# A change to a kernel

A Trainium2 kernel in raw Bass. Each change is traced through the code before it is run; then its result is given, and at the end why.

## The inputs

From the reference program:

~~~python
kernel_name = 'mk_conv_attn_hybrid_d2_conv_nchw384_bd3b13'
~~~

The reference program's inputs, by name, type and shape:

~~~text
x: float32 [8, 384, 32, 32]
L0_conv_norm_w: float32 [384]
L0_conv_in_proj_w: float32 [768, 384]
L0_conv_conv1d_w: float32 [384, 4]
L0_conv_conv1d_b: float32 [384]
L0_conv_x_proj_w: float32 [56, 384]
L0_conv_dt_proj_w: float32 [384, 24]
L0_conv_dt_proj_b: float32 [384]
L0_conv_A_log: float32 [384, 16]
L0_conv_D_param: float32 [384]
L0_conv_out_proj_w: float32 [384, 384]
L0_conv_scale_mod: float32 [1]
L0_conv_dw_w: float32 [384, 3, 3]
L0_conv_dw_b: float32 [384]
L0_conv_res_scale: float32 [1]
L1_attn_Wq: float32 [384, 384]
L1_attn_bq: float32 [384]
L1_attn_Wk: float32 [384, 384]
L1_attn_bk: float32 [384]
L1_attn_Wv: float32 [384, 384]
L1_attn_bv: float32 [384]
L1_attn_Wo: float32 [384, 384]
L1_attn_bo: float32 [384]
L1_ffn_c_fc_1: float32 [1536, 32]
L1_ffn_c_fc_2: float32 [1, 12]
L1_ffn_c_proj_1: float32 [32, 1536]
L1_ffn_c_proj_2: float32 [12, 1]
~~~

## The kernel

This version passes the check below. Parts that the changes do not touch are left out, as marked.

~~~python
from contextlib import ExitStack
import concourse.bass as bass
from concourse import mybir
F32 = mybir.dt.float32
BF16 = mybir.dt.bfloat16
ALU = mybir.AluOpType
ACT = mybir.ActivationFunctionType
AX = mybir.AxisListType.X
NB, C, HH, WW = 8, 384, 32, 32
L = HH * WW
KT = C // 128
HALF = L // 2
NS = 16
NTAP = 4
RANK = 24
NH, DH = 6, 64
QT = L // 128
FF = 1536
NF = FF // 128
KI = 32
WP = WW + 2
UP = L + 2 * (NTAP - 1)
ROWS = 2 * NS * KT
DROWS = NS * KT
VK = KT - 1
NG2 = 2 * NS
# ... lines 27 to 33 stand in the diff
NV = V_A + NS
GROUPS = []
for _h in range(0, NH, 2):
    for _g in (_h, _h + 1):
# ... lines 38 to 42 left out
NG = len(GROUPS)
NPJ = 20
FGRP = 3
NFG = NF // FGRP
# ... lines 47 to 82 left out
def hybrid_block(nc, x, chan, scal, k128, k32, w_in, w_x, w_dt, w_out, wq, wk, wv, wo, fc1, fc2, pr1, pr2, kept, bc_rows, out):
    with ExitStack() as ctx:
        def sb(name, shape, dt=F32):
            return ctx.enter_context(nc.sbuf_tensor(name, shape, dt))
        def sem(name):
            return ctx.enter_context(nc.semaphore(name))
# ... lines 89 to 112 left out
        zs = sb("zs", [128, KT, L])
        hb = [sb(f"hb{i}", [128, L]) for i in range(NHB)]
# ... lines 115 to 120 left out
        early = c_row[0][:, 0:256]
        xa = sb("xa", [128, KT, L])
# ... lines 123 to 128 left out
        xr_a, xr_b, xr_rest = pt[:, 0:HALF].bitcast(BF16), pt[:, HALF:L].bitcast(BF16), prob
# ... lines 130 to 144 left out
        lnx_of = [xn1, xn2]
# ... lines 146 to 152 left out
        pB = ctx.enter_context(nc.psum_tensor("pB", [128, 4, HALF], F32))
        pBC = [pB[:, 2 * i:2 * i + 2, :].rearrange("p b t -> p (b t)") for i in range(2)]
        pW = ctx.enter_context(nc.psum_tensor("pW", [128, 4, HALF], F32))
# ... lines 156 to 160 left out
        first_in, eps_set = sem("first_in"), sem("eps_set")
        consts_in, prep_act, prep_dve, prep_pe, prep_pool, fc_split = (
            sem(n) for n in ("consts_in", "prep_act", "prep_dve", "prep_pe", "prep_pool", "fc_split"))
        kept_set, xn_in, win_in, out_dma, kept_in = (
            sem(n) for n in ("kept_set", "xn_in", "win_in", "out_dma", "kept_in"))
        kept_add = [sem(f"kept_add{k}") for k in range(KT)]
        pad_zero, sq_ready, ms_ready, ms_log, rstd_ready, xn_ready, ip_ready, ip_evac = (
            sem(n) for n in ("pad_zero", "sq_ready", "ms_ready", "ms_log", "rstd_ready", "xn_ready", "ip_ready",
                             "ip_evac"))
        dw_step, tap_ready, tap_added, sig_ready, loc_ready, cd_ready, cv_ready, uc_ready, uc1_raw, uc1_ready, zs_ready = (
            sem(n) for n in ("dw_step", "tap_ready", "tap_added", "sig_ready", "loc_ready", "cd_ready", "cv_ready",
                             "uc_ready", "uc1_raw", "uc1_ready", "zs_ready"))
        xd_ready, xd_evac, yd_ready = (sem(n) for n in ("xd_ready", "xd_evac", "yd_ready"))
        dt_ready, sum_ready, sp_abs, sp_exp, sp_ready, delta_ready, du_ready = (
            sem(n) for n in ("dt_ready", "sum_ready", "sp_abs", "sp_exp", "sp_ready", "delta_ready", "du_ready"))
        skip_added = sem("skip_added")
# ... lines 177 to 182 stand in the diff
        q_in, k_in, v_in, op_in, o_in = (sem(n) for n in ("q_in", "k_in", "v_in", "op_in", "o_in"))
        pad_e, pad_o, qp_ready = (sem(n) for n in ("pad_e", "pad_o", "qp_ready"))
        yz_ready, op_ready, xa_ready = (sem(n) for n in ("yz_ready", "op_ready", "xa_ready"))
        ln_mean, ln_xc, ln_sq, ln_var, ln_log, ln_rs, ln_xn = (
            sem(n) for n in ("ln_mean", "ln_xc", "ln_sq", "ln_var", "ln_log", "ln_rs", "ln_xn"))
        pj_ready, pj_evac, s_ready, nmax_ready, p_ready, tr_ready, pt_ready, pv_done, rinv_ready, ctx_ready = (
# ... lines 189 to 194 stand in the diff
                             "x2_ready"))
        LOG_EXP = "natural_log_exp_and_others"
        def at(per, b, n):
            v = b * per + n
            return max(v, 0) if isinstance(v, int) else v
        def alone(b):
            return isinstance(b, int) and b == NB
        def scores_bank(b, n):
            return pBC[0] if alone(b) and n % 2 else pS
        def prob_bank(b, half):
            return pBC[1][:, half * HALF:(half + 1) * HALF] if alone(b) else pW[:, 2 + half, :]
        def halves(b, g):
            return (0, 1) if alone(b) or g % 2 == 0 else (1, 0)
        def value_bank(b, g):
            return pW[:, 3 if alone(b) else 2 + g % 2, :]
        def hidden_bank(b, g):
            return pB if alone(b) and (g + g // NFG) % 2 else pW
        def out_bank(t):
            return pW[:, (t + 2) % 4, :]
        def norms(b):
            return min(b + 2, NB) if isinstance(b, int) else b + 2
        def evacs(b):
            return 12 * NB if isinstance(b, int) and b >= NB - 1 else at(12, b + 1, 6)
        def ring(b):
            return 4 if alone(b) else 2
        def proj_bank(b, n):
            return pW[:, (n + 2) % 4 if alone(b) else n % 2, :]
        def proj_tile(n):
            return (n % KT, n // KT) if n < 6 else ((n - 14) // 2, n % 2)
        def wo_bank(n):
            return pW[:, n % 2 if n < 4 else n - 2, :]
        def prepares(b):
            return not (isinstance(b, int) and b >= NB - 1)
        def latest(b):
            return min(b, NB - 1) if isinstance(b, int) else b
# ... lines 230 to 237 left out
        def landed(r):
            return 16 * (r // KT + 1)
# ... lines 240 to 245 left out
        def _(sp):
# ... lines 247 to 278 left out
            def beside_rows(kind, n, b, more):
# ... lines 280 to 290 left out
                elif (kind, n) == ("scores", LAST[NH - 2] + 2):
                    sp.wait_ge(s_ready, at(NG, a, LAST[NH - 2] + 1))
                    load_weight(o_w, wo, o_in)
                elif (kind, n) == ("ctx_t", 0) and not alone(b) and not more:
                    sp.wait_ge(s_ready, at(NG, a, NG))
                    load_weight(k_w, wk, k_in)
                elif (kind, n) == ("ctx_t", 5) and more:
                    sp.wait_ge(ct_evac, at(6, a, 6))
                    sp.dma_start(ip_w, w_in.rearrange("(k p) e -> p k e", p=128)).then_inc(win_in, 16)
                elif (kind, n) == ("wo", 5) and not alone(b) and not more:
                    sp.wait_ge(wo_ready, at(6, a, 6))
                    load_weight(v_w, wv, v_in)
# ... lines 303 to 308 stand in the diff
            def iteration(b, layer0, layer1, more):
                if layer0:
                    sp.dma_start(kept[b], x[b]).then_inc(kept_set, 16)
# ... lines 312 to 314 left out
                    for g in range(2, NG2 + 2):
# ... lines 316 to 322 left out
                        if g == NS + 2 and more and not layer1:
                            sp.wait_ge(m1_done, at(ROWS, b, DROWS))
                            load_next(b + 1)
                        for r in range(KT * (g - 2), KT * (g - 1)):
                            for kind, n in beside(r, layer1, more):
                                beside_rows(kind, n, b, more)
                    sp.wait_ge(da_ready, at(ROWS, b, ROWS))
# ... lines 330 to 332 left out
                    if not more:
                        sp.wait_ge(op_ready, at(6, b, 6))
                        load_weight(q_w, wq, q_in)
                else:
                    for kind, n in ALONE:
# ... lines 338 to 344 stand in the diff
            sp.wait_ge(kept_in, 16 * NB)
            sp.wait_ge(q_in, 16 * NB)
            sp.wait_ge(k_in, 16 * NB)
            sp.wait_ge(v_in, 16 * NB)
            sp.wait_ge(op_in, 16 * NB)
            sp.wait_ge(o_in, 16 * NB)
        NFIRST, NCONST = 16 * 7, 16 * 8
        @block.tensor
        def _(pe):
# ... lines 354 to 362 left out
            def project(bank, w, cols, src, toks, done):
                for k in range(KT):
                    mm = pe.matmul(bank, w[:, k, cols], src[:, k, toks], start=(k == 0), stop=(k == KT - 1))
                mm.then_inc(done, 1)
            def in_project(b, lo, hi):
                for t in range(lo, hi):
# ... lines 369 to 379 left out
                    for k in range(KT):
                        mm = pe.matmul(bank, ip_w[:, k, 128 * m:128 * m + 128],
# ... lines 382 to 384 left out
            def causal(b, d, lo, hi):
                pe.wait_ge(cd_ready, (3 if b == 0 else 3 * b) if isinstance(b, int) else at(3, b, 0))
                for i in range(lo, hi):
# ... lines 388 to 400 left out
                    for j in range(NTAP):
                        off = (j if d == 0 else 2 * (NTAP - 1) - j) + c * HALF
                        mm = pe.matmul(pW[:, 2 + i % 2 if d else (i + 3) % 4, :], cd[m][:, 128 * j:128 * j + 128],
                                       up[:, m, off:off + HALF], start=(j == 0), stop=(j == NTAP - 1))
                    mm.then_inc(cv_ready, 1)
            def steps_in(b, d):
# ... lines 407 to 410 left out
                for c in range(2):
                    for k in range(KT):
                        mm = pe.matmul(pW[0:56, 2 * d + c, :], xp_w[:, k, :], uc[d][:, k, c * HALF:(c + 1) * HALF],
                                       start=(k == 0), stop=(k == KT - 1))
                mm.then_inc(xd_ready, 1)
            def out_project(b, lo, hi):
                for t in range(lo, hi):
                    m, c = t % KT, t // KT
                    if t == 0:
                        pe.wait_ge(yz_ready, at(3, b, 3))
                        pe.wait_ge(op_in, at(16, b, 16))
                        pe.wait_ge(x2_ready, at(2, b, 0))
                    if t < 4 and not (isinstance(b, int) and b == NB - 1):
                        pe.wait_ge(delta_ready, at(6, b + 1, 1 + t // 2))
                    elif t >= 4:
                        pe.wait_ge(xa_ready, at(6, b, t - 3))
                    project(out_bank(t), op_w, slice(128 * m, 128 * m + 128), zs,
                            slice(c * HALF, (c + 1) * HALF), op_ready)
            def average(bank, src, toks, done):
                for k in range(KT):
                    mm = pe.matmul(bank, ones_c, src[:, k, toks], start=(k == 0), stop=(k == KT - 1))
                mm.then_inc(done, 1)
            def step_size(b, d, k):
# ... lines 434 to 441 left out
                for c in range(2):
                    mm = pe.matmul(dt_bank[g][:, c * HALF:(c + 1) * HALF], dt_w[d][:, 128 * k:128 * k + 128],
                                   dtr[d][:, c * HALF:(c + 1) * HALF], start=True, stop=True)
                mm.then_inc(dt_ready, 1)
            def scores(b, n):
# ... lines 447 to 449 left out
                if alone(b):
                    pe.wait_ge(m2_done, at(ROWS, a, ROWS))
                    if n >= 2:
                        pe.wait_ge(p_ready, at(NG, a, n - 1))
                elif n:
                    pe.wait_ge(p_ready, at(NG, a, n))
                for h, i, c0 in GROUPS[n]:
# ... lines 457 to 464 left out
                    mm = pe.matmul(bank[:, end - 128:end], ident_bf[:, :], causal_bf[:, :], start=False, stop=True)
                mm.then_inc(s_ready, 1)
            def transpose_prob(b, g):
                a = b - 1
                pe.wait_ge(p_ready, at(NG, a, g + 1))
                for n, half in enumerate(halves(b, g)):
                    if g:
                        pe.wait_ge(pt_ready, at(2 * NG, a, 2 * g))
                    if g and n and not alone(b):
                        pe.wait_ge(ctx_ready, at(NG, a, g))
                    for j in range(4):
# ... lines 476 to 481 stand in the diff
                    causal(b, 1, n, n + 1)
                elif kind == "step_x":
                    steps_in(b, 1)
# ... lines 485 to 497 stand in the diff
                        average(pW[:, c, :], sq_of[n], slice(c * HALF, (c + 1) * HALF), ln_var)
                elif kind == "proj":
                    if n == 0:
# ... lines 501 to 505 left out
                    pe.wait_ge(ln_xn, at(2, a, 1 if n < (KT if alone(b) else 1) else 2))
# ... lines 507 to 513 left out
                    else:
                        j = n - 6
                        for k in range(KT):
                            mm = pe.matmul(bank[:, 0:C], xn1[:, k, 128 * j:128 * j + 128], v_w[:, k, :],
                                           start=(k == 0), stop=(k == KT - 1))
                        mm.then_inc(pj_ready, 1)
# ... lines 520 to 530 left out
                elif kind == "values":
                    if n:
                        g = n - 1
                        if alone(b):
                            pe.wait_ge(ctx_ready, at(NG, a, g))
                        for m, half in enumerate(halves(b, g)):
                            pe.wait_ge(pt_ready, at(2 * NG, a, 2 * g + 1 + m))
                            part = [(t, h, j, c0 + 128 * j) for t, (h, i, c0) in enumerate(GROUPS[g])
                                    for j in range(i + 1) if (c0 + 128 * j) // HALF == half]
                            for q, (t, h, j, col) in enumerate(part):
                                mm = pe.matmul(value_bank(b, g)[:, DH * t:DH * t + DH], pt[:, col:col + 128],
                                               vtok[:, j, DH * h:DH * h + DH], start=(m == 0 and q == 0),
                                               stop=(m == 1 and q == len(part) - 1))
                        mm.then_inc(pv_done, 1)
                elif kind == "ctx_t":
                    m, c = n % KT, n // KT
                    pe.wait_ge(ctx_ready, at(NG, a, NG))
                    if n >= 4:
                        pe.wait_ge(ct_evac, at(6, a, n - 3))
                    for j in range(4):
                        mm = pe.transpose(pW[:, (n + 2) % 4, 128 * j:128 * j + 128],
                                          ctxk[:, 4 * c + j, 128 * m:128 * m + 128], ident)
# ... lines 553 to 558 stand in the diff
                    if n in (2, 3):
                        pe.wait_ge(wo_add, at(6, a, n - 1))
                    elif n >= 4 and prepares(b):
                        pe.wait_ge(ms_log, at(1, b + 1, 1))
                    project(wo_bank(n), o_w, slice(128 * m, 128 * m + 128), ctxT,
                            slice(c * HALF, (c + 1) * HALF), wo_ready)
                elif kind == "mlp_in":
                    for c in range(2):
                        pe.wait_ge(ln_xc, at(4, a, 3 + c))
                        if prepares(b):
                            pe.wait_ge(ip_evac, at(12, b + 1, 1 + c))
                        for k in range(KT):
                            mm = pe.matmul(pW[:, 2 + c, :], kin_w[:, k, :],
                                           xn2[:, k, c * HALF:(c + 1) * HALF], start=(k == 0), stop=(k == KT - 1))
                        mm.then_inc(xr_ready, 1)
                elif kind == "mlp":
                    c, q = n // (NFG + 1), n % (NFG + 1)
                    g = c * NFG + q
# ... lines 577 to 583 stand in the diff
                            pe.wait_ge(p_ready, at(NG, a, NG))
                            pe.wait_ge(pt_ready, at(2 * NG, a, 2 * NG))
                            if g >= 2:
                                pe.wait_ge(h_ready, at(2 * NFG, a, g if g == NFG else g - 1))
                        elif g:
                            pe.wait_ge(h_ready, at(2 * NFG, a, g))
                        if q == (1 if alone(b) else 0) and c:
                            pe.wait_ge(x2_ready, at(2, a, c))
                        for f in range(FGRP):
                            ft = FGRP * q + f
                            pe.matmul(bank[:, f, :], fc_bf[:, 128 * ft:128 * ft + 128], xr_a[:, toks],
                                      start=True, stop=False)
                            mm = pe.matmul(bank[:, f, :], fc_bf[0:2 * KI, 128 * ft:128 * ft + 128],
                                           xr_b[0:2 * KI, toks], start=False, stop=True)
                        mm.then_inc(fc_ready, 1)
                    if not alone(b):
                        if q < NFG:
# ... lines 601 to 603 left out
                    if q >= 1:
                        pe.wait_ge(h_ready, at(2 * NFG, a, g))
                        if q == 1 and c:
                            pe.wait_ge(r_evac, at(2, a, c))
                        for f in range(FGRP):
                            ft = FGRP * (q - 1) + f
                            mm = pe.matmul(pW[0:KI, 3, :], pr_w[:, ft, :], hid[:, (g - 1) % 2, f, :],
                                           start=(ft == 0), stop=(ft == NF - 1))
                        mm.then_inc(r_done, 1)
                elif kind == "mlp_out":
                    toks = slice(n * HALF, (n + 1) * HALF)
                    for m in range(KT):
                        pe.matmul(pW[:, m, :], ident, xa[:, m, toks], start=True, stop=False)
# ... lines 617 to 623 stand in the diff
                    pe.wait_ge(xd_evac, at(4, b + 1, 0))
                    pe.wait_ge(sq_ready, at(3, b + 1, 3))
                    for c in range(2):
                        average(pW[:, 2 + c, :], xsq, slice(c * HALF, (c + 1) * HALF), ms_ready)
                elif kind == "next_in":
                    if n in (2, 3):
                        pe.wait_ge(xr_raw, at(2, b - 1, n - 1))
                    in_project(b + 1, n, n + 1)
            def iteration(b, layer0, layer1, more):
                if layer0:
# ... lines 634 to 645 left out
                    if layer1:
                        out_project(b - 1, 0, 6)
                    in_project(b, 6, 12)
                    for r, d, n, k in rows():
# ... lines 650 to 656 stand in the diff
            samples(pe, iteration)
        @block.scalar
        def _(act):
            def prepare():
# ... lines 661 to 664 left out
                act.copy(ident_bf[:, :], ident)
                act.copy(causal_bf[:, :], early[:, 0:128]).then_inc(prep_act, 1)
            def narrow_copies(b, d):
                act.wait_ge(xd_ready, at(2, b, d + 1))
                bank = pT if d else pS
                act.copy(bc_raw[d], bank[0:32, :]).then_inc(xd_evac, 1)
                act.copy(dtr[d][0:RANK, :], bank[32:56, :]).then_inc(xd_evac, 1)
            def soft_abs(b, d, k):
                if d == 0:
                    act.wait_ge(delta_ready, at(6, b, 0))
                    act.wait_ge(y_in[(2, 0, 1)[k]], at(YIN, b, 0))
                elif k:
                    act.wait_ge(sum_ready, at(3, b, k))
                else:
                    act.wait_ge(kept_add[2], at(16, b, 16))
                act.wait_ge(dt_ready, at(6, b, 3 * d + k + 1))
                act.activation(soft[d][k][:, :], dt_bank[KT * d + k][:, :], ACT.Abs).then_inc(sp_abs, 1)
# ... lines 682 to 722 left out
            def gates(b, lo, hi):
                for k in BRANCH[lo:hi]:
                    if k < VK:
                        act.wait_ge(dw_step, at(9 * VK, b, 9 * (k + 1)))
                    else:
                        act.wait_ge(tap_added, at(8, b, 8))
                    act.activation(taps[k], taps[k], ACT.Sigmoid).then_inc(sig_ready, 1)
# ... lines 730 to 776 left out
            def item(kind, n, b, early):
# ... lines 778 to 797 left out
                elif kind == "step_copy" and not early:
                    act.wait_ge(du_ready, at(6, b, 4 + n))
                    act.wait_ge(xa_ready, at(6, b, 0))
                    act.copy(delta[1][:, n, :], dt_bank[KT + n][:, :]).then_inc(delta_ready, 1)
                elif kind == "ln_var" and early:
                    for c in range(2):
                        if n == 0:
                            act.wait_ge(du_ready, at(6, latest(b), 3))
                        else:
                            act.wait_ge(m1_done, at(ROWS, latest(b), DROWS))
                        act.wait_ge(ln_xc, at(4, a, 2 * n + c + 1))
# ... lines 809 to 814 stand in the diff
                        act.activation(bank, bank, ACT.Ln, bias=eps5).then_inc(ln_log, inc)
                        act.wait_ge(ln_log, at(4, a, 2 * n + c))
                        act.activation(bank, bank, ACT.Exp, scale=-0.5).then_inc(ln_rs, inc)
                elif (kind, n) == ("proj", 17) and early:
                    pad_query(b, 0)
                elif kind == "proj" and not early:
                    act.wait_ge(pj_ready, at(NPJ, a, n + 1))
                    act.wait_ge(ln_var, at(4, a, 2))
                    if n >= 14 and n % 2 == 0 and not alone(b):
                        act.wait_ge(skip_added, at(KT, b, skips_to(n // 2 - 7)))
                    bank = proj_bank(b, n)
                    if n < 6 or n >= 14:
                        m, c = proj_tile(n)
                        toks = slice(c * HALF, (c + 1) * HALF)
# ... lines 829 to 835 left out
                elif kind == "scores" and early:
                    if n == 0:
                        act.wait_ge(bc_out[0], at(16, latest(b), 16))
                        act.wait_ge(bc_out[1], at(16, latest(b), 16))
# ... lines 840 to 844 left out
                elif kind == "values" and early:
                    if n:
                        g = n - 1
                        for m, half in enumerate(halves(b, g)):
                            act.wait_ge(tr_ready, at(2 * NG, a, 2 * g + m + 1))
                            if g:
                                act.wait_ge(pv_done, at(NG, a, g))
                            act.copy(pt[:, half * HALF:(half + 1) * HALF], prob_bank(b, half)).then_inc(pt_ready, 1)
                    if n < NG:
                        act.wait_ge(nmax_ready, at(NG, a, n + 1))
                        if n:
                            act.wait_ge(tr_ready, at(2 * NG, a, 2 * n))
                        if n >= 2:
                            act.wait_ge(ctx_ready, at(NG, a, n - 1))
# ... lines 859 to 866 left out
                elif kind == "values" and not early and n == NG:
                    scale_ctx(b, NG - 1)
                elif kind == "ctx_t" and not early:
                    m, c = n % KT, n // KT
# ... lines 871 to 886 stand in the diff
                    c, q = n // (NFG + 1), n % (NFG + 1)
                    g = c * NFG + q
                    if q < NFG:
                        act.wait_ge(fc_ready, at(2 * NFG, a, g + 1))
                        if g >= 2:
                            act.wait_ge(r_done, at(2 * NFG, a, g - 1))
                        act.activation(hid[:, g % 2, :, :], hidden_bank(b, g)[:, 0:FGRP, :], ACT.Gelu).then_inc(h_ready, 1)
                        if not alone(b):
                            act.preload_act_table_set(LOG_EXP)
                    else:
# ... lines 897 to 904 stand in the diff
                    act.wait_ge(pv_done, at(NG, b, 0))
                    for k in range(KT):
                        act.activation(xsq[:, k, :], xnext[:, k, :], ACT.Square).then_inc(sq_ready, 1)
                elif kind == "next_rstd" and not early:
                    act.wait_ge(ms_ready, at(2, b + 1, 2))
                    act.wait_ge(tr_ready, at(2 * NG, b, 0))
# ... lines 911 to 915 left out
            def iteration(b, layer0, layer1, more):
                if layer0:
                    if isinstance(b, int) and b == 0:
                        act.preload_act_table_set(LOG_EXP)
# ... lines 920 to 923 left out
                            copy_u(0, t)
                        act.wait_ge(prep_dve, 2)
                    for i in range(6):
# ... lines 927 to 940 stand in the diff
                        act.wait_ge(fc_split, 5)
                    for k in range(2):
                        skip(b, 0, k)
                    for r, d, n, k in rows():
                        for kind, i in beside(r, layer1, more):
                            item(kind, i, b, True)
                        if r + 1 < ROWS:
                            decay(b, r + 1)
                        for kind, i in beside(r, layer1, more):
# ... lines 950 to 957 left out
        def _(dve):
# ... lines 959 to 961 left out
            def split_hidden():
# ... lines 963 to 965 left out
                dve.tensor_tensor(fc_raw, fc_raw, fc_bf[:, :], ALU.subtract).then_inc(fc_split, 1)
# ... lines 967 to 1000 left out
            def times_u1(b, k):
                dve.wait_ge(sum_ready, at(3, b, k + 1))
                dve.wait_ge(yd_ready, at(6, b, 6))
                dve.tensor_tensor(du[1][:, k, :], dt_bank[KT + k][:, :], uc[1][:, k, :], ALU.mult).then_inc(du_ready, 1)
            def times_u(b, k):
                dve.wait_ge(delta_ready, at(6, b, k + 1))
                dve.wait_ge(m1_done, at(ROWS, b, 0))
                dve.tensor_tensor(du[0][:, k, :], delta[0][:, k, :], uc[0][:, k, :], ALU.mult).then_inc(du_ready, 1)
            def depthwise(b, k):
                for j in range(9):
# ... lines 1011 to 1014 left out
                    if j == 0:
                        dve.wait_ge(xn_ready, at(3, b, 3))
                        dve.wait_ge(m2_done, at(ROWS, b, k - 1))
                        dve.tensor_scalar(acc, win, w, vec[:, k, V_DWB:V_DWB + 1], ALU.mult, ALU.add)\
                           .then_inc(dw_step, 1)
                    else:
                        dve.wait_ge(dw_step, at(9 * VK, b, step))
                        dve.scalar_tensor_tensor(out=acc, in0=win, scalar=w, in1=acc, op0=ALU.mult,
                                                 op1=ALU.add).then_inc(dw_step, 1)
            def local(b, k):
                dve.wait_ge(sig_ready, at(KT, b, BRANCH.index(k) + 1))
                for i in range(KT):
                    dve.wait_ge(y_in[i], at(YIN, b, 0))
                dve.scalar_tensor_tensor(out=gate[k].rearrange("p (h w) -> p h w", w=WW),
                                         in0=taps[k].rearrange("p (h w) -> p h w", w=WW), scalar=rs_col,
# ... lines 1030 to 1039 stand in the diff
                dve.wait_ge(op_ready, at(6, b, t + 1))
                dve.wait_ge(kept_in, at(16, b, 16))
                dve.wait_ge(out_dma, at(16, b, 0))
                dve.scalar_tensor_tensor(out=xa[:, m, toks], in0=out_bank(t), scalar=g_col,
                                         in1=xres[:, m, toks], op0=ALU.mult, op1=ALU.add).then_inc(xa_ready, 1)
            def scan_row(b, r, n, k, d):
                dve.wait_ge(da_ready, at(ROWS, b, r + 1))
                dve.wait_ge(m1_done, at(ROWS, b, r + 1))
                buf = pBC[r % 2][:, :]
                dve.tensor_tensor_scan(flow(d, buf), flow(d, buf), flow(d, hb[r % NHB][:, :]), 0.0,
                                       ALU.mult, ALU.add).then_inc(scan_done, 1)
            def output_row(b, r, n, k, d):
                g = NS * d + n
                if k == 0:
                    dve.wait_ge(c_in[g % 2], at(16 * NS, b, 16 * (g // 2 + 1)))
# ... lines 1055 to 1060 stand in the diff
                    finish(a, n)
                elif kind == "step_sum" and not early:
# ... lines 1063 to 1078 stand in the diff
                        dve.wait_ge(ln_rs, at(4, a, 2 * n + c + 1))
                        dve.tensor_tensor(lnx_of[n][:, :, toks], lnx_of[n][:, :, toks],
                                          pW[:, c:c + 1, :].broadcast_to([128, KT, HALF]), ALU.mult)\
                           .then_inc(ln_xn, 1)
                elif kind == "values" and early and n < NG:
                    dve.wait_ge(s_ready, at(NG, a, n + 1))
                    if n >= 2:
                        dve.wait_ge(p_ready, at(NG, a, n - 1))
# ... lines 1087 to 1091 left out
                elif (kind == "scores" and early == (n not in CROWDED) and n >= 2
                      or kind == "values" and not early and n == NG):
                    g = n - 2 if kind == "scores" else n - 1
                    st, nt = 2 * (g % 2), len(GROUPS[g])
                    dve.wait_ge(p_ready, at(NG, a, g + 1))
                    if g >= 2:
                        dve.wait_ge(ctx_ready, at(NG, a, g - 1))
                    dve.reciprocal(stat[:, 2, st:st + nt], stat[:, 1, st:st + nt]).then_inc(rinv_ready, 1)
# ... lines 1100 to 1118 stand in the diff
                       .then_inc(xr_step, 1)
                elif kind == "next_norm" and not early:
                    dve.wait_ge(wo_ready, at(6, b, 0))
# ... lines 1122 to 1127 left out
                    for k in range(KT):
                        dve.scalar_tensor_tensor(out=xnp[:, k, 1:1 + HH, 1:1 + WW],
# ... lines 1130 to 1132 left out
                                                 op0=ALU.mult, op1=ALU.mult).then_inc(xn_ready, 1)
            def iteration(b, layer0, layer1, more):
                if layer0:
# ... lines 1136 to 1147 left out
                    for r, d, n, k in rows():
                        for kind, i in beside(r, layer1, more):
# ... lines 1150 to 1154 left out
                            times_u(b, 2)
                        for kind, i in beside(r, layer1, more):
                            item(kind, i, b, False)
# ... lines 1158 to 1163 stand in the diff
                        item(kind, i, b, True)
                        item(kind, i, b, False)
            for b in range(NB + 1):
                iteration(b, b < NB, b > 0, b < NB - 1)
        @block.gpsimd
        def _(pool):
# ... lines 1170 to 1172 left out
            def diagonals():
                for m in range(KT):
                    pool.tensor_tensor(cd[m].rearrange("p (j e) -> p j e", j=NTAP),
                                       ident.unsqueeze(1).broadcast_to([128, NTAP, 128]),
                                       vec[:, m, V_CW:V_CW + NTAP].unsqueeze(2).broadcast_to([128, NTAP, 128]),
                                       ALU.mult).then_inc(cd_ready, 1)
# ... lines 1179 to 1200 left out
            def gated(b):
                for k in range(KT):
                    pool.wait_ge(y_in[k], at(YIN, b, YIN))
                    pool.wait_ge(zs_ready, at(3, b, k + 1))
                    pool.tensor_tensor(zs[:, k, :], y[:, k, :], zs[:, k, :], ALU.mult).then_inc(yz_ready, 1)
            def keep_local(b, k):
                pool.wait_ge(loc_ready, at(KT, b, BRANCH.index(k) + 1))
                pool.dma_start(kept[b][128 * k:128 * k + 128, :], gate[k], accum_op=ALU.add).then_inc(kept_add[k], 16)
            def input_row(b, r):
# ... lines 1210 to 1217 left out
                if r >= NHB:
                    pool.wait_ge(y_in[(r - NHB) % KT], at(YIN, b, landed(r - NHB)))
                pool.tensor_tensor(hb[r % NHB][:, :], du[d][:, k, :], b_row[g % 2][:, :], ALU.mult)\
                    .then_inc(m1_done, 1)
            def sum_row(b, r):
                k = r % KT
                pool.wait_ge(m2_done, at(ROWS, b, r + 1))
                if r == SKIP[k]:
                    pool.wait_ge(yd_ready, at(6, b, KT + skips_to(k)))
                    pool.tensor_tensor(hb[r % NHB][:, :], hb[r % NHB][:, :], skip_row[k], ALU.add).then_inc(skip_added, 1)
                    pool.wait_ge(skip_added, at(KT, b, skips_to(k)))
                if r < KT:
                    pool.wait_ge(yd_ready, at(6, b, 3))
# ... lines 1231 to 1236 stand in the diff
                    if layer1:
                        gated(b - 1)
                    pool.wait_ge(kept_set, at(16, b, 16))
                    for r in range(ROWS):
                        for kind, i in beside(r, layer1, more):
                            item(kind, i, b, more)
# ... lines 1243 to 1252 stand in the diff
            for b in range(NB + 1):
                iteration(b, b < NB, b > 0, b < NB - 1)
def constants():
# ... lines 1256 to 1261 left out
    k32 = np.zeros((KI, 2 * C), np.float32)
# ... lines 1263 to 1273 left out
    at = {n[8:]: np.asarray(v) for n, v in inputs.items() if n.startswith("L1_attn_")}
# ... lines 1275 to 1305 left out
~~~

## The check

Each version is built for the chip and then run in the instruction-level simulator with its race detector on. The run must end, and the outputs must be finite and agree with the reference within bounds. A version can fail by a data race, a semaphore race, a deadlock, NaN or inf, wrong values, a read of memory that it has not written, or a refusal by the build. The simulator fills memory that was never written with NaN and refuses most reads of bytes that still belong to an earlier tile.

## Change 1, to the kernel above

~~~diff
--- before.py
+++ after.py
@@ -27,7 +27,7 @@
 NHB = 5
 YIN = 16 * 2 * NS
 LAG = 2
-TAPS = (0, 3, 4, 6, 7, 8, 8)
+TAPS = (0, 3, 3, 4, 5, 6, 6)
 BRANCH = (0, 2, 1)
 (V_NW, V_CB, V_DTB, V_D, V_DWB, V_BQ, V_BK, V_BV, V_BO) = range(9)
 V_CW, V_DW, V_A = 9, 13, 22
@@ -177,6 +177,7 @@
         da_ready, m1_done, scan_done, m2_done = (
             sem(n) for n in ("da_ready", "m1_done", "scan_done", "m2_done"))
         y_in = [sem(f"y_in{k}") for k in range(KT)]
+        y_added = [sem(f"y_added{k}") for k in range(KT)]
         bc_out = [sem(f"bc_out{d}") for d in range(2)]
         b_in = [sem(f"b_in{i}") for i in range(2)]
         c_in = [sem(f"c_in{i}") for i in range(2)]
@@ -189,6 +190,7 @@
             sem(n) for n in ("pj_ready", "pj_evac", "s_ready", "nmax_ready", "p_ready", "tr_ready", "pt_ready",
                              "pv_done", "rinv_ready", "ctx_ready"))
         ct_ready, ct_evac, wo_ready, wo_add = (sem(n) for n in ("ct_ready", "ct_evac", "wo_ready", "wo_add"))
+        fo_part, x2_part = sem("fo_part"), sem("x2_part")
         xr_raw, xr_scaled = sem("xr_raw"), sem("xr_scaled")
         xr_ready, xr_step, fc_ready, h_ready, r_done, r_evac, fo_ready, x2_ready = (
             sem(n) for n in ("xr_ready", "xr_step", "fc_ready", "h_ready", "r_done", "r_evac", "fo_ready",
@@ -303,6 +305,14 @@
                 elif (kind, n) == ("scores", 16) and more:
                     sp.wait_ge(m1_done, at(ROWS, b, DROWS))
                     load_next(b + 1)
+                elif (kind, n) == ("mlp_add", 0) and alone(b):
+                    sp.wait_ge(x2_ready, at(2, a, 1))
+                    sp.dma_start(out[a].rearrange("(k p) t -> p k t", p=128)[:, :, 0:HALF], xa[:, :, 0:HALF])\
+                      .then_inc(out_dma, 16)
+                elif (kind, n) == ("mlp_add", 1) and alone(b):
+                    for m in range(KT):
+                        sp.wait_ge(x2_part, m + 1)
+                        sp.dma_start(out[a][128 * m:128 * m + 128, HALF:L], xa[:, m, HALF:L]).then_inc(out_dma, 16)
                 elif (kind, n) == ("mlp_add", 1):
                     sp.wait_ge(x2_ready, at(2, a, 2))
                     sp.dma_start(out[a].rearrange("(k p) t -> p k t", p=128), xa[:, :, :]).then_inc(out_dma, 16)
@@ -338,7 +348,7 @@
                         beside_rows(kind, n, b, more)
             for b in range(NB + 1):
                 iteration(b, b < NB, b > 0, b < NB - 1)
-            sp.wait_ge(out_dma, 16 * NB)
+            sp.wait_ge(out_dma, 16 * (NB + KT))
             sp.wait_ge(win_in, 16 * (NB - 1))
             sp.wait_ge(xn_in, 16 * NB)
             sp.wait_ge(kept_set, 16 * NB)
@@ -476,6 +486,13 @@
                         mm = pe.transpose(prob_bank(b, half)[:, 128 * j:128 * j + 128],
                                           prob[:, half * HALF + 128 * j:half * HALF + 128 * j + 128], ident)
                     mm.then_inc(tr_ready, 1)
+            def mean(a, n, c):
+                if n == 0:
+                    pe.wait_ge(xa_ready, at(6, a, 3 * c + 3))
+                    pe.wait_ge(ip_evac, at(12, latest(a + 1), 12))
+                else:
+                    pe.wait_ge(wo_add, at(6, a, 3 * c + 3))
+                average(pW[:, c, :], xa, slice(c * HALF, (c + 1) * HALF), ln_mean)
             def item(kind, n, b):
                 a = b - 1
                 if kind == "conv":
@@ -485,13 +502,8 @@
                 elif kind == "step_in":
                     step_size(b, 1, n)
                 elif kind == "ln_mean":
-                    for c in range(2):
-                        if n == 0:
-                            pe.wait_ge(xa_ready, at(6, a, 3 * c + 3))
-                            pe.wait_ge(ip_evac, at(12, latest(b), 12))
-                        else:
-                            pe.wait_ge(wo_add, at(6, a, 3 * c + 3))
-                        average(pW[:, c, :], xa, slice(c * HALF, (c + 1) * HALF), ln_mean)
+                    for c in range(1 if alone(b) else 0, 2):
+                        mean(a, n, c)
                 elif kind == "ln_var":
                     for c in range(2):
                         pe.wait_ge(ln_sq, at(4, a, 2 * n + c + 1))
@@ -553,6 +565,8 @@
                     mm.then_inc(ct_ready, 1)
                 elif kind == "wo":
                     m, c = n % KT, n // KT
+                    if n == 5 and alone(b):
+                        mean(a, 1, 0)
                     if n == 0:
                         pe.wait_ge(o_in, at(16, a, 16))
                     pe.wait_ge(ct_evac, at(6, a, 6 if n >= 2 else n + 3))
@@ -577,7 +591,7 @@
                     def hidden(g):
                         c, q, bank = g // NFG, g % NFG, hidden_bank(b, g)
                         toks = slice(c * HALF, (c + 1) * HALF)
-                        pe.wait_ge(xr_step, at(5, a, 5))
+                        pe.wait_ge(xr_step, at(5, a, 10 if alone(b) and c else 5))
                         if g == 0:
                             pe.wait_ge(ip_evac, evacs(b))
                         if alone(b):
@@ -617,7 +631,10 @@
                     pe.wait_ge(r_evac, at(2, a, n + 1))
                     for m in range(KT):
                         mm = pe.matmul(pW[:, m, :], kout_w[:, 128 * m:128 * m + 128], rr[:, toks], start=False, stop=True)
-                    mm.then_inc(fo_ready, 1)
+                        if alone(b) and n:
+                            mm.then_inc(fo_part, 1)
+                    if not (alone(b) and n):
+                        mm.then_inc(fo_ready, 1)
                 elif kind == "next_mean":
                     pe.wait_ge(ct_evac, at(6, b - 1, 6))
                     pe.wait_ge(delta_ready, at(6, b + 1, 0))
@@ -650,7 +667,9 @@
                         for kind, i in beside(r, layer1, more):
                             item(kind, i, b)
                     if not more:
-                        out_project(b, 0, 6)
+                        out_project(b, 0, 5)
+                        mean(b, 0, 0)
+                        out_project(b, 5, 6)
                 else:
                     for kind, i in ALONE:
                         item(kind, i, b)
@@ -809,6 +828,8 @@
                         toks = slice(c * HALF, (c + 1) * HALF)
                         act.activation(sq_of[n][:, :, toks], lnx_of[n][:, :, toks], ACT.Square).then_inc(ln_sq, 1)
                 elif kind == "ln_rs" and not early:
+                    if alone(b):
+                        act.preload_act_table_set(LOG_EXP)
                     for bank, c in [(pW[:, 0, :], 1), (pW[:, 1, :], 2)] if alone(b) else [(pS, 2)]:
                         inc = 1 if alone(b) else 2
                         act.wait_ge(ln_var, at(4, a, 2 * n + c))
@@ -871,16 +892,26 @@
                     act.wait_ge(ct_ready, at(6, a, n + 1))
                     act.activation(ctxT[:, m, c * HALF:(c + 1) * HALF], pW[:, (n + 2) % 4, :], ACT.Identity,
                                    bias=vec[:, m, V_BV:V_BV + 1]).then_inc(ct_evac, 1)
+                elif kind == "mlp_raw" and not early and alone(b):
+                    act.wait_ge(pv_done, at(NG, a, NG))
+                    for c in range(2):
+                        toks = slice(c * HALF, (c + 1) * HALF)
+                        act.wait_ge(xr_ready, at(2, a, c + 1))
+                        act.copy(xr_rest[:, toks], pW[:, 2 + c, :]).then_inc(xr_raw, 1)
+                        act.wait_ge(xr_scaled, at(2, a, c + 1))
+                        act.copy(xr_a[:, toks], xr_rest[:, toks]).then_inc(xr_step, 1)
+                        act.wait_ge(xr_step, at(5, a, 5 * c + 2))
+                        act.copy(xr_b[:, toks], xr_rest[:, toks]).then_inc(xr_step, 1)
                 elif kind == "mlp_raw" and not early:
                     act.wait_ge(pv_done, at(NG, a, NG))
                     act.wait_ge(xn_ready, at(3, norms(b), 0))
                     for c in range(2):
                         act.wait_ge(xr_ready, at(2, a, c + 1))
                         act.copy(xr_rest[:, c * HALF:(c + 1) * HALF], pW[:, 2 + c, :]).then_inc(xr_raw, 1)
-                elif kind == "mlp_cast" and early:
+                elif kind == "mlp_cast" and early and not alone(b):
                     act.wait_ge(xr_scaled, at(2, a, 2))
                     act.copy(xr_a, xr_rest[:, :]).then_inc(xr_step, 1)
-                elif kind == "mlp_low" and early:
+                elif kind == "mlp_low" and early and not alone(b):
                     act.wait_ge(xr_step, at(5, a, 2))
                     act.copy(xr_b, xr_rest[:, :]).then_inc(xr_step, 1)
                 elif kind == "gelu" and not early or kind == "mlp" and n % (NFG + 1) == NFG and not early:
@@ -897,8 +928,13 @@
                         act.wait_ge(r_done, at(2 * NFG, a, g))
                         act.copy(rr[:, c * HALF:(c + 1) * HALF], pW[0:KI, 3, :]).then_inc(r_evac, 1)
                 elif kind == "mlp_add" and not early:
-                    act.wait_ge(fo_ready, at(2, a, n + 1))
-                    act.copy(xa[:, :, n * HALF:(n + 1) * HALF], pW[:, 0:3, :]).then_inc(x2_ready, 1)
+                    if alone(b) and n:
+                        for m in range(KT):
+                            act.wait_ge(fo_part, m + 1)
+                            act.copy(xa[:, m, HALF:L], pW[:, m, :]).then_inc(x2_part, 1)
+                    else:
+                        act.wait_ge(fo_ready, at(2, a, n + 1))
+                        act.copy(xa[:, :, n * HALF:(n + 1) * HALF], pW[:, 0:3, :]).then_inc(x2_ready, 1)
                 elif kind == "next_square" and early:
                     act.wait_ge(xn_in, at(16, b + 1, 16))
                     act.wait_ge(du_ready, at(6, b, 3) if not isinstance(b, int) or b >= 0 else 0)
@@ -927,14 +963,17 @@
                         tap_row_of(b, TAPS[i], TAPS[i + 1])
                         silu_u(b, i)
                     tap_row_of(b, TAPS[6], 9)
-                    gates(b, 0, 2)
+                    gates(b, 0, 1)
                     narrow_copies(b, 0)
+                    gates(b, 1, 2)
+                    soft_abs(b, 0, 0)
                     gates(b, 2, 3)
                     act.preload_act_table_set(LOG_EXP)
                     for k in range(KT):
                         if k == 2:
                             decay(b, 0)
-                        soft_abs(b, 0, k)
+                        if k:
+                            soft_abs(b, 0, k)
                         soft_exp(b, 0, k)
                         soft_log(b, 0, k)
                     if isinstance(b, int) and b == 0:
@@ -1030,10 +1069,13 @@
                                          in1=xnp[:, k, 1:1 + HH, 1:1 + WW], op0=ALU.mult, op1=ALU.mult)\
                    .then_inc(loc_ready, 1)
             def last_gated(b):
-                for k in range(KT):
-                    dve.wait_ge(y_in[k], at(YIN, b, YIN))
-                    dve.wait_ge(zs_ready, at(3, b, k + 1))
-                    dve.tensor_tensor(zs[:, k, :], y[:, k, :], zs[:, k, :], ALU.mult).then_inc(yz_ready, 1)
+                k, r = KT - 1, ROWS - 1
+                dve.wait_ge(m2_done, at(ROWS, b, ROWS))
+                dve.wait_ge(y_in[k], at(YIN, b, landed(r) - 16))
+                dve.tensor_tensor(y[:, k, :], y[:, k, :], hb[r % NHB][:, :], ALU.add).then_inc(y_added[k], 1)
+                dve.wait_ge(y_added[k], 1)
+                dve.wait_ge(zs_ready, at(3, b, k + 1))
+                dve.tensor_tensor(zs[:, k, :], y[:, k, :], zs[:, k, :], ALU.mult).then_inc(yz_ready, 1)
             def finish(b, t):
                 m, c = t % KT, t // KT
                 toks = slice(c * HALF, (c + 1) * HALF)
@@ -1055,6 +1097,15 @@
                 dve.wait_ge(scan_done, at(ROWS, b, r + 1))
                 dve.tensor_tensor(hb[r % NHB][:, :], pBC[r % 2][:, :], c_row[g % 2][:, :], ALU.mult)\
                    .then_inc(m2_done, 1)
+            def centre(b, n, c):
+                toks = slice(c * HALF, (c + 1) * HALF)
+                if n == 0:
+                    dve.wait_ge(ip_ready, at(12, latest(b), 12))
+                else:
+                    dve.wait_ge(xn_ready, at(3, norms(b), 0))
+                dve.wait_ge(ln_mean, at(4, b - 1, 2 * n + c + 1))
+                dve.tensor_tensor(lnx_of[n][:, :, toks], xa[:, :, toks],
+                                  pW[:, c:c + 1, :].broadcast_to([128, KT, HALF]), ALU.subtract).then_inc(ln_xc, 1)
             def item(kind, n, b, early):
                 a = b - 1
                 if kind == "finish" and not early:
@@ -1063,16 +1114,8 @@
                     soft_sum(b, 1, n)
                     times_u1(b, n)
                 elif kind == "ln_xc" and not early:
-                    for c in range(2):
-                        toks = slice(c * HALF, (c + 1) * HALF)
-                        if n == 0:
-                            dve.wait_ge(ip_ready, at(12, latest(b), 12))
-                        else:
-                            dve.wait_ge(xn_ready, at(3, norms(b), 0))
-                        dve.wait_ge(ln_mean, at(4, a, 2 * n + c + 1))
-                        dve.tensor_tensor(lnx_of[n][:, :, toks], xa[:, :, toks],
-                                          pW[:, c:c + 1, :].broadcast_to([128, KT, HALF]),
-                                          ALU.subtract).then_inc(ln_xc, 1)
+                    for c in range(1 if alone(b) else 0, 2):
+                        centre(b, n, c)
                 elif kind == "ln_apply" and not early:
                     for c in range(2):
                         toks = slice(c * HALF, (c + 1) * HALF)
@@ -1100,19 +1143,34 @@
                 elif kind == "wo_add" and not early:
                     t, m, c = n, n % KT, n // KT
                     toks = slice(c * HALF, (c + 1) * HALF)
+                    if n == 5 and alone(b):
+                        centre(b, 1, 0)
                     dve.wait_ge(wo_ready, at(6, a, t + 1))
                     dve.scalar_tensor_tensor(out=xa[:, m, toks], in0=wo_bank(t), scalar=vec[:, m, V_BO:V_BO + 1],
                                              in1=xa[:, m, toks], op0=ALU.add, op1=ALU.add).then_inc(wo_add, 1)
+                elif kind == "mlp_scale" and early and alone(b):
+                    for c in range(2):
+                        toks = slice(c * HALF, (c + 1) * HALF)
+                        dve.wait_ge(ln_rs, at(4, a, 3 + c))
+                        dve.wait_ge(xr_raw, at(2, a, c + 1))
+                        dve.tensor_tensor(xr_rest[:, toks], xr_rest[:, toks], pW[:, c, :], ALU.mult).then_inc(xr_scaled, 1)
+                        dve.wait_ge(xr_step, at(5, a, 5 * c + 1))
+                        dve.tensor_tensor(xr_rest[:, toks], xr_rest[:, toks], xr_a[:, toks], ALU.subtract)\
+                           .then_inc(xr_step, 1)
+                        dve.wait_ge(xr_step, at(5, a, 5 * c + 3))
+                        dve.tensor_copy(xr_a[3 * KI:4 * KI, toks], xr_b[3 * KI:4 * KI, toks]).then_inc(xr_step, 1)
+                        dve.tensor_tensor(xr_b[0:KI, toks], xr_rest[0:KI, toks], xr_b[0:KI, toks], ALU.subtract)\
+                           .then_inc(xr_step, 1)
                 elif kind == "mlp_scale" and early:
                     for c in range(2):
                         part = xr_rest[:, c * HALF:(c + 1) * HALF]
                         dve.wait_ge(ln_rs, at(4, a, 3 + c))
                         dve.wait_ge(xr_raw, at(2, a, c + 1))
                         dve.tensor_tensor(part, part, pW[:, c, :], ALU.mult).then_inc(xr_scaled, 1)
-                elif kind == "mlp_split" and not early:
+                elif kind == "mlp_split" and not early and not alone(b):
                     dve.wait_ge(xr_step, at(5, a, 1))
                     dve.tensor_tensor(xr_rest[:, :], xr_rest[:, :], xr_a, ALU.subtract).then_inc(xr_step, 1)
-                elif kind == "mlp_fix" and not early:
+                elif kind == "mlp_fix" and not early and not alone(b):
                     dve.wait_ge(xr_step, at(5, a, 3))
                     dve.tensor_copy(xr_a[3 * KI:4 * KI, :], xr_b[3 * KI:4 * KI, :]).then_inc(xr_step, 1)
                     dve.tensor_tensor(xr_b[0:KI, :], xr_rest[0:KI, :], xr_b[0:KI, :], ALU.subtract)\
@@ -1158,6 +1216,8 @@
                     if not more:
                         last_gated(b)
                         for t in range(6):
+                            if t == 5:
+                                centre(b + 1, 0, 0)
                             finish(b, t)
                 else:
                     for kind, i in ALONE:
@@ -1231,6 +1291,14 @@
                 else:
                     pool.wait_ge(y_in[k], at(YIN, b, landed(r) - 16))
                 pool.dma_start(y[:, k, :], hb[r % NHB][:, :], accum_op=ALU.add).then_inc(y_in[k], 16)
+            def last_row(b, k):
+                r = ROWS - KT + k
+                pool.wait_ge(m2_done, at(ROWS, b, r + 1))
+                pool.wait_ge(y_in[k], at(YIN, b, landed(r) - 16))
+                pool.tensor_tensor(y[:, k, :], y[:, k, :], hb[r % NHB][:, :], ALU.add).then_inc(y_added[k], 1)
+                pool.wait_ge(y_added[k], 1)
+                pool.wait_ge(zs_ready, at(3, b, k + 1))
+                pool.tensor_tensor(zs[:, k, :], y[:, k, :], zs[:, k, :], ALU.mult).then_inc(yz_ready, 1)
             def iteration(b, layer0, layer1, more):
                 if layer0:
                     depthwise(b)
@@ -1243,10 +1311,14 @@
                         input_row(b, r)
                         if r < KT:
                             keep_local(b, (1, 0, 2)[r])
-                        if r >= LAG:
+                        if r >= LAG and (more or r - LAG < ROWS - KT):
                             sum_row(b, r - LAG)
-                    for r in range(ROWS - LAG, ROWS):
-                        sum_row(b, r)
+                    if more:
+                        for r in range(ROWS - LAG, ROWS):
+                            sum_row(b, r)
+                    else:
+                        for k in range(KT - 1):
+                            last_row(b, k)
                 else:
                     for kind, i in ALONE:
                         item(kind, i, b, False)
~~~

### Trace

1. Diff inventory.
- TAPS: new tap boundaries for ScalarE.
- New semaphores y_added[k], fo_part, x2_part.
- SP: the last batch's output leaves as one DMA for half 0 and three for half 1; final out_dma count changes.
- PE: `mean` extracted; for the last batch, mean(·,0,0) moves before out_project tile 5 and mean(·,1,0) before wo tile 5.
- PE `hidden`: the xr_step wait becomes 5 for c=0 and 10 for c=1 when alone.
- PE mlp_out: fo_part per m for half 1.
- ACT: preload at ln_rs, per-half mlp_raw with casts, per-tile x2 copies, gates and soft_abs reordered.
- DVE: last_gated handles row 95 only; `centre` extracted; mlp_scale per half includes split and fix.
- Pool: last_row for rows 93 and 94.

2. TAPS. The loop uses i=0..5 with TAPS[i], TAPS[i+1]: 0-3, 3-3, 3-4, 4-5, 5-6, 6-6, then 6-9. All of 0..8 are covered once. Whether an empty range is harmless depends on tap_row_of, which is left out.

3. Gates and soft_abs. soft_abs(b,0,0) runs before gates(b,2,3) and is skipped at k=0 later, so sp_abs still counts three. Its waits are delta_ready (6b), y_in and dt_ready (6b+1). dt_ready depends on dtr from narrow_copies, which precedes it. The order holds.

4. Final rows of b=7. ROWS=96, LAG=2. The loop calls sum_row for r-2 < 93, i.e. 0..92. last_row(0) takes r=93 and last_row(1) takes r=94; DVE takes 95. landed(95)=16*32=512, minus 16 is 496, which is exactly the total after row 92 for k=2 (landed(92)=16*31). The same count covers rows 90 and 91 for k=0,1. Each in-place add is followed by a wait on y_added[k] before the product reads y. Three yz_ready increments come from two engines, and PE waits at(3,7,3)=24, the full total. No visible wait wants y_in at 8*512. Closed on the visible lines.

5. mean(7,0,0). It writes pW bank 0. out_bank(t)=(t+2)%4 gives banks 2,3,0,1,2,3, so bank 0 was tile 2, and `pe.wait_ge(xa_ready, at(6, a, 3))` means finish(2) has read it. DVE issues centre(8,0,0) before finish(5), while PE issues the mean before tile 5, so no cycle forms. ln_mean value: at(4,7,1)=29, the first increment of that sample. Whether xn1 shares bytes with xres or another live buffer stands in omitted lines.

6. mean(7,1,0) at wo 5. wo_bank is 0,1,0,1,2,3. Bank 0's last user is tile 2, evacuated at wo_add 3, which is the wait. centre then waits ln_mean 31, the third increment. Bank 1 is left to c=1, which waits wo_add 6. Any aliasing of xn2 with ctxT is not visible.

7. Output. In mlp_out n=1, all three ident matmuls precede the three kout matmuls. PE matmuls complete in program order, as the Trainium skill's TensorE page states, so fo_part 1 implies xa half 1 has been read. ACT reads bank m while PE writes bank m+1. SP waits x2_part m+1. Total out_dma is 7*16 + 16 + 48 = 176 = 16*(8+3). x2_ready ends at 15, and no visible wait asks for 16 in the last sample.

8. xr_step, a=7, base 35. Half 0: ACT xr_a gives 36, DVE subtract 37, ACT xr_b 38, DVE tensor_copy 39, DVE tensor_tensor 40. Half 1: ACT xr_a waits xr_scaled 16, which comes from a DVE instruction issued after those of 39 and 40; VectorE is strict FIFO. It then gives 41, and the rest run to 45. The counts do not mix. The fix operands share quadrant 0. Could ACT wait for ln_rs behind mlp_raw in its own queue? That depends on the order of ALONE, which is left out.

9. What did the old `at(5, a, 5)` protect besides xr_a and xr_b? In the old code all of xr_step 1..5 followed `act.wait_ge(xr_scaled, at(2, a, 2))`, so both products with pW[:, 0, :] and pW[:, 1, :] were finished before hidden(0). Now hidden(0) has c=0 and waits only xr_step 40.

10. Where does hidden(0) write? hidden_bank(8,0): (0 + 0)%2 = 0, so pW. The loop `for f in range(FGRP)` with `pe.matmul(bank[:, f, :], ..., start=True, stop=False)` writes pW banks 0, 1 and 2. Bank 1 holds the rstd of half 1: ACT's ln_rs writes it with Exp for (pW[:, 1, :], 2).

11. Who still reads bank 1? DVE mlp_scale, c=1: `dve.tensor_tensor(xr_rest[:, toks], xr_rest[:, toks], pW[:, c, :], ALU.mult)`. This instruction stands after the one that raises xr_step to 40, and waits ln_rs and xr_raw 16.

12. Does another PE wait close it? hidden(0) also waits ip_evac, p_ready NG and pt_ready 2*NG, all met long before; the h_ready wait is only for g >= 2 and x2_ready only for c=1. mlp_in waits ln_xc and ip_evac, not xr_scaled. ln_var waits ln_sq. The lines choosing the order of hidden calls when alone are omitted, but a mere call order adds no dependence on xr_scaled 16. In time: at 40, DVE turns to the half 1 product over 512 fp32 columns while PE starts three-bank matmuls, bank 1 being second. Both touch pW bank 1 over all 128 partitions, unordered. The skill's PSUM page says a TensorE write against a VectorE read of one bank and quadrant is a collision; here PE also replaces the rstd that DVE is to read.

13. Is bank 2 or 3 also open? mlp_in wrote bank 2 for half 0; ACT's raw copy of it precedes 36, so bank 2 is free. Bank 3 (half 1 raw) is not written by hidden(0). The first value matmul into pW[0:KI, 3, :] waits h_ready 1 only; ACT issues the Gelu after all of its mlp_raw, so bank 3 was read before. Bank 1 alone is exposed.

14. Weighing. The y rows, means, output split and xr_step counts hold on the printed lines. Open points are `tap_row_of`, aliases and ALONE's order, none shown. The relaxed wait in hidden leaves PE's write of pW bank 1 unordered against DVE's half 1 read of rstd. The forecast is a data race on that PSUM bank in the last sample's MLP, with wrong values only as its consequence.

Verdict before the run: it fails with a data race (chance of passing: 6 in 100).

### Result

The version failed with a data race.

~~~text
PsumBankConflict: PSUM bank conflict (core 0): PE WRITE(pW) and the earlier DVE READ(pW) both use PSUM bank 5, partitions 0-31, and nothing orders them: the earlier instruction is DVE instruction #2675 and engine PE is only synchronized with DVE instructions through #2674.
Prior Instruction I-15934 : DVE TensorTensor wait:S[xr_raw]>=16 out=[dt.float32@prob_set+512:[[1024, 128], [1, 512]]] in=[dt.float32@prob_set+512:[[1024, 128], [1, 512]], dt.float32@pW_set+512:[[2048, 128], [1, 512]]] op=AluOpType.mult  update:S[xr_scaled]++1
Current Instruction I-5524 :  PE Matmult out=[dt.float32@pW_set+512:[[2048, 128], [1, 512]]] in=[dt.bfloat16@pt_set:[[2048, 128], [1, 512]], dt.bfloat16@fc_bf_set+128:[[1536, 128], [1, 128]]] start_tensor_calc=True stop_tensor_calc=False tile_size=(128, 128) tile_position=(0, 0) 
~~~

## Trying a fix

Steps 9 to 12 found this fault. Bank 5 is `pW` bank 1: DVE #2675, the `xr_raw` 16 product that raises `xr_scaled` to 16, reads it. The PE matmul of hidden(0), f=1, writes it, ordered only through #2674. PE must wait for that product.

~~~diff
--- before.py
+++ after.py
@@ -593,4 +593,6 @@
                         toks = slice(c * HALF, (c + 1) * HALF)
                         pe.wait_ge(xr_step, at(5, a, 10 if alone(b) and c else 5))
+                        if g == 0 and alone(b):
+                            pe.wait_ge(xr_scaled, at(2, a, 2))
                         if g == 0:
                             pe.wait_ge(ip_evac, evacs(b))
~~~

For a=7 the wait asks for `xr_scaled` 16, its final total, so bank 1 is read before any hidden matmul on `pW`. The product needs only `mlp_in`, the rstd and the raw copies, none of which waits for hidden(0), so no cycle forms. The half 0 and half 1 `xr_step` counts stay as they were. The main risk is a later fault in the split output or left-out aliases, which the first stop hid. Chance of passing: 86 in 100.

The patched version passed the check.

The run confirms that the `xr_scaled` wait closes the last fault the check had to report; the patched version was not run on a chip. It cures the fault and gives up overlap of `hidden(0)` with half 1's raw copy and product. A wait before f=1 could serve too. With `pB` as the first bank, hidden(1) would write `pW` behind the same `xr_step` 40, so it would need the `xr_scaled` wait instead. "The product needs only `mlp_in`, the rstd and the raw copies" is false: DVE first waits `xr_step` 36 and 38.

## Why change 1 failed

The rule that decides is in the Trainium skill's PSUM page: two engines on one bank and quadrant must be ordered. In the passing kernel every `xr_step` increment followed `act.wait_ge(xr_scaled, at(2, a, 2))`, so both products had read pW. That page measures such overlaps as `PSUM_COLLISION` with wrong reads, and PE would also replace the rstd, so a chip is exposed to harm (not run).

The trace in hindsight. The forecast was right, by the real cause, and steps 9 to 12 decided it. Step 8 is false in "The fix operands share quadrant 0": the copy works on `3 * KI:4 * KI`, partitions 96 to 127, quadrant 3; only the `tensor_tensor` is on 0 to 31. The copy has one tensor input, so nothing follows from the slip. Step 12 is false in "mlp_in waits ln_xc and ip_evac": the `ip_evac` wait stands under `if prepares(b):`, which is false for b=8, so the last sample's `mlp_in` waits only `ln_xc` of the two; the conclusion is unchanged. Step 13's "ACT issues the Gelu after all of its mlp_raw" rested on the order of ALONE, which is left out. Steps 2, 5 and 6 left `tap_row_of` and buffer aliases open; the patched version passed with those lines unchanged, so the simulator raised none of them.

To carry over. When a whole-tile chain is split into halves and a consumer's wait comes to cover only the first half, list every PSUM bank the consumer writes and check that the second half's reads and writes of those banks are still ordered against it.
